# A change to a kernel

A Trainium2 kernel in raw Bass. Each change is traced through the code before it is run; then its result is given, and at the end why.

## The inputs

From the reference program:

~~~python
kernel_name = 'mk_gnn_resnorm_d2_gnn_r8_77a32c'
~~~

The reference program's inputs, by name, type and shape:

~~~text
x: float32 [6250, 128]
src: int32 [200000]
dst: int32 [200000]
edge_attr_128: float32 [200000, 128]
L0_gnn_msg_W1: float32 [384, 128]
L0_gnn_msg_b1: float32 [128]
L0_gnn_msg_W2: float32 [128, 128]
L0_gnn_msg_b2: float32 [128]
L0_gnn_upd_W1: float32 [256, 128]
L0_gnn_upd_b1: float32 [128]
L0_gnn_upd_W2: float32 [128, 128]
L0_gnn_upd_b2: float32 [128]
L0_gnn_ln_gamma: float32 [128]
L0_gnn_ln_beta: float32 [128]
L1_gnn_W1: float32 [256, 128]
L1_gnn_b1: float32 [128]
L1_gnn_W2: float32 [128, 128]
L1_gnn_b2: float32 [128]
~~~

## The kernel

This version passes the check below. Parts that the changes do not touch are left out, as marked.

~~~python
import numpy as np
import concourse.bass as bass
from concourse import mybir
from contextlib import ExitStack
F32, BF16, F16, I32 = mybir.dt.float32, mybir.dt.bfloat16, mybir.dt.float16, mybir.dt.int32
ALU = mybir.AluOpType
ACT = mybir.ActivationFunctionType
AX = mybir.AxisListType
N_NODES, N_EDGES, D = 6250, 200000, 128
P = 128
QT, GQ = 4, 7
GT = QT * GQ
GE = GT * P
GROUPS = -(-N_EDGES // GE)
TILES = GROUPS * GT
QUADS = GROUPS * GQ
EP = TILES * P
NB = -(-N_NODES // P)
NP_ = NB * P
NW = NP_ + P
SPREAD = -(-(EP - N_EDGES) // (NP_ - N_NODES))
W0 = 20
WIN = [(0, W0), (2, 10), (5, 12), (8, 12)]
AB = 25
A2 = 2 * AB
ROFF = [A2 * sum(w for _, w in WIN[:j]) for j in range(QT)]
# ... lines 27 to 32 stand in the diff
CH = 7
CHUNKS = NB // CH
CN = CH * P
HN = CN // 2
SW = D + 1
SWP = 132
EPS = 1e-5
SKIP = 8192
def bass_gnn_two_layers(nc, x_nm, xT, eT, src_pt, dst_pt, src_row, dst_row, dst_first, dst_last,
# ... lines 42 to 45 left out
    P_d = dram("P_d", (NP_, D), F32)
    Q_d = dram("Q_d", (NW, 3 * D), BF16)
    rel_d = dram("rel_d", (EP,), BF16)
    A_d = dram("A_d", (GROUPS, P, NB * P), BF16)
    acc_d = dram("acc_d", (NW, SWP), F32)
    x1_d = dram("x1_d", (NP_, D), F32)
    deg_d = dram("deg_d", (NP_,), F32)
    rdeg_d = dram("rdeg_d", (NP_,), F32)
    with ExitStack() as top:
        def sem(name, ctx=top):
            return ctx.enter_context(nc.semaphore(name))
        def sb(name, shape, dt=F32, ctx=top):
            return ctx.enter_context(nc.sbuf_tensor(name, shape, dt))
        sumT = sb("sumT", [P, NW])
        deg = sb("deg", [P, NW])
        flag = sb("flag", [1, 1], I32)
        offs = sb("offs", [1, QUADS], I32)
        gbase = sb("gbase", [1, GROUPS], I32)
# ... lines 64 to 69 stand in the diff
        eps_col = sb("eps_col", [P, 1])
        u1a, wagg, bagg, u2 = sb("u1a", [P, D]), sb("wagg", [P, D]), sb("bagg", [1, D]), sb("u2", [P, D])
        ub1_sb, ub2bc, gbc, bbc = sb("ub1_sb", [P, 1]), sb("ub2bc", [P, D]), sb("gbc", [P, D]), sb("bbc", [P, D])
        with ExitStack() as both:
# ... lines 74 to 81 stand in the diff
            i_in = [sem(f"i_in{k}") for k in range(2)]
            names = locals()
            run_parts(nc, (build_prepare, build_edges), ("", ""), lambda n: sem(n, both), names)
        with ExitStack() as ctx:
            build_nodes(nc, ctx, lambda n: sem(n, ctx), lambda n, s, d=F32: sb(n, s, d, ctx), locals())
# ... lines 87 to 109 left out
        @block.vector
        def _(dve):
            for part in parts:
                part["vector"](dve)
def build_prepare(nc, ctx, sem, sb, v):
# ... lines 115 to 120 stand in the diff
    b1bc = sb("b1bc", [P, D])
    RP, RQ = 98, 4
    RC = RQ * QT * P
    R_i, RB_i, relR = sb("R_i", [RP, RC + 1], I32), sb("RB_i", [RP, RQ], I32), sb("relR", [RP, RC], BF16)
    falls = sb("falls", [RP, RC], BF16)
# ... lines 126 to 132 stand in the diff
    PR, QR = 4, 4
    Pst = [sb(f"Pst{i}", [P, CH, D]) for i in range(PR)]
    qf = [sb(f"qf{i}", [P, CH, D]) for i in range(2)]
    qr = [sb(f"qr{i}", [P, CH, D]) for i in range(2)]
    Qst = [sb(f"Qst{i}", [P, CH, 3, D], BF16) for i in range(QR)]
    zeros = sb("zeros", [P, 3 * D], BF16)
    ps_p, ps_q = ([ctx.enter_context(nc.psum_tensor(f"ps_{n}{i}", [P, 8, D], F32)) for i in range(2)] for n in "pq")
    w_in, b_in, t_in, r_in, s_in = sem("w_in"), sem("b_in"), sem("t_in"), sem("rows_in"), sem("s_in")
    u_in, wt, flag_ready, weights_ready = sem("u_in"), sem("wt"), sem("flag_ready"), sem("weights_ready")
    x_in = [sem(f"x_in{i}") for i in range(CHUNKS)]
    made, dv, p_mm, q_mm, p_out, q1_out, q2_out, r_out, q3_out, qf_out = (
        sem(n) for n in ("made", "dv", "p_mm", "q_mm", "p_out", "q1_out", "q2_out", "r_out", "q3_out", "qf_out"))
    rel_ready, bad_ready, bad_sum, st_z, st_r = (
        sem(n) for n in ("rel_ready", "bad_ready", "bad_sum", "st_z", "st_r"))
    st_p = [sem(f"st_p{i}") for i in range(PR)]
    st_q = [sem(f"st_q{i}") for i in range(QR)]
    def sync(sp):
        sp.dma_start(wab[:], v["mW1"][0:2 * D, :].rearrange("(c k) n -> k c n", c=2)).then_inc(w_in, 16)
        sp.dma_start(b1bc[:], v["mb1"].partition_broadcast(P)).then_inc(b_in, 16)
# ... lines 152 to 154 left out
        rows = v["dst_row"]
        sp.dma_start(R_i[:], bass.AP(rows.tensor, rows.offset, [[RC, RP], [1, RC + 1]])).then_inc(r_in, 16)
# ... lines 157 to 161 left out
        for to, a in ((v["ub2bc"], v["ub2"]), (v["gbc"], v["gamma"]), (v["bbc"], v["beta"])):
            sp.dma_start(to[:], a.partition_broadcast(P)).then_inc(u_in, 16)
        sp.wait_ge(made, 5)
        sp.dma_start(Q_d[NP_:NW, :], zeros[:]).then_inc(st_z, 16)
# ... lines 166 to 169 left out
        sp.wait_ge(rel_ready, 1)
        sp.dma_start(rel_d.rearrange("(r c) -> r c", c=RC), relR[:]).then_inc(st_r, 16)
        for c in range(CHUNKS):
            sp.wait_ge(q3_out, c + 1)
            sp.dma_start(Q_d[c * CN:(c + 1) * CN, :].rearrange("(p j) n -> p j n", j=CH),
# ... lines 175 to 181 stand in the diff
                sp.dma_start(v["first_i0"][:], v["dst_first"][0:GT].partition_broadcast(P)).then_inc(v["i_in"][0], 16)
    def gpsimd(pool):
        pool.iota(pid_i[:], [[0, 1]], base=0, channel_multiplier=1).then_inc(made, 1)
        pool.iota(iota[:], [[1, 1000]], base=0, channel_multiplier=0, allow_small_or_imprecise_dtypes=True).then_inc(made, 1)
# ... lines 186 to 191 stand in the diff
        pool.memset(v["deg"][0:1, :], 0.0).then_inc(made, 1)
        pool.wait_ge(made, 6)
        for m in (ident, identb):
            pool.affine_select(out=m[:], in_=m[:], compare_op=ALU.not_equal, fill=1.0, base=0,
                               pattern=[[-1, P]], channel_multiplier=1).then_inc(made, 1)
# ... lines 197 to 199 left out
        for c in range(GT):
            q, t = divmod(c, QT)
            pool.indirect_dma_start(v["gath"][:, q, t * D:(t + 1) * D], None, P_d,
                                    bass.IndirectOffsetOnAxis(ap=v["src_i"][0][:, c:c + 1], axis=0)).then_inc(v["g_in"][q], 16)
    def tensor(pe):
        pe.wait_ge(w_in, 16)
        def table(c, half):
            ps, done, free = ((ps_p, p_mm, p_out), (ps_q, q_mm, qf_out))[half]
# ... lines 208 to 210 left out
            for j in range(CH):
                nodes = xT_sb[:, c * CN:(c + 1) * CN].rearrange("k (p j) -> k j p", j=CH)[:, j, :]
                last = nc.tensor.matmul(ps[c % 2][:, j, :], nodes, wab[:, half, :], start=True, stop=True)
# ... lines 214 to 217 left out
        for half in range(2):
            for c in range(2, CHUNKS):
                table(c, half)
        pe.wait_ge(u_in, 160)
        pe.wait_ge(made, 8)
        nc.tensor.matmul(ps_p[1][:, 0, :], mw2[:], ident[:], is_transpose=True, start=True, stop=True).then_inc(wt, 1)
# ... lines 224 to 230 left out
    def scalar(act):
        firsts, lasts = v["dst_first"], v["dst_last"]
        with nc.allow_non_contiguous_dma(reason="one word for each quad"):
            act.dma_start(RB_i[:], firsts[0:TILES].rearrange("(r q t) -> r q t", q=RQ, t=QT)[:, :, 0]).then_inc(r_in, 16)
        act.dma_start(F_i[:], bass.AP(firsts.tensor, firsts.offset, [[GT, GROUPS], [1, GT + 1]])).then_inc(t_in, 16)
        act.dma_start(L_i[:], lasts.rearrange("(g t) -> g t", t=GT)).then_inc(t_in, 16)
        act.dma_start(F1_i[:], firsts[0:TILES].rearrange("(a t) -> a t", a=1)).then_inc(t_in, 16)
        act.dma_start(v["src_i"][0][:], v["src_pt"][:, 0:GT]).then_inc(s_in, 16)
        def copy_p(c):
# ... lines 240 to 242 left out
            nc.scalar.activation(Pst[c % PR][:], ps_p[c % 2][:, 0:CH, :], ACT.Copy).then_inc(p_out, 1)
        def first_part(c):
# ... lines 245 to 247 left out
            nc.scalar.activation(Qst[c % QR][:, :, 0, :], qf[c % 2][:], ACT.Copy).then_inc(q1_out, 1)
        def second_part(c):
            act.wait_ge(r_out, c + 1)
            nc.scalar.activation(Qst[c % QR][:, :, 1, :], qr[c % 2][:], ACT.Copy).then_inc(q2_out, 1)
# ... lines 252 to 264 left out
        nc.scalar.activation(mw2T[:], ps_p[1][:, 0, :], ACT.Copy).then_inc(wt, 1)
        act.wait_ge(wt, 3)
        nc.scalar.activation(v["wagg"][:], ps_p[1][:, 1, :], ACT.Copy)
        nc.scalar.activation(v["bagg"][:], ps_p[1][0:1, 2, :], ACT.Copy).then_inc(weights_ready, 1)
    def vector(dve):
        n = [0]
        def link(ins):
            n[0] += 1
            ins.then_inc(dv, 1)
            dve.wait_ge(dv, n[0])
        V = nc.vector
        def checks():
            link(V.memset(bad1[:], 0.0))
            V.memset(bad[:], 0.0)
            dve.wait_ge(r_in, 32)
            rows4 = lambda t: t.rearrange("p (q e) -> p q e", q=RQ)
            V.tensor_tensor(rows4(relR[:]), rows4(R_i[:, 0:RC]),
                            RB_i[:].unsqueeze(2).broadcast_to([RP, RQ, QT * P]), ALU.subtract).then_inc(rel_ready, 1)
            link(V.tensor_tensor(falls[:], R_i[:, 0:RC], R_i[:, 1:RC + 1], ALU.is_gt))
            V.reduce_sum(bad1[0:RP, 0:1], falls[:], AX.X)
            dve.wait_ge(t_in, 48)
            F = F_i[:, 0:GT]
            q3 = lambda t: t.rearrange("p (q t) -> p q t", t=QT)
            Fq = q3(F)[:, :, 0:1].broadcast_to([GROUPS, GQ, QT])
            V.tensor_tensor(q3(dF[:]), q3(F), Fq, ALU.subtract)
            link(V.tensor_tensor(q3(dL[:]), q3(L_i[:]), Fq, ALU.subtract))
            for j, (w0, w) in enumerate(WIN):
                V.tensor_scalar(q3(bad[:, 0, :])[:, :, j], q3(dF[:])[:, :, j], float(w0), None, ALU.is_lt)
                V.tensor_scalar(q3(bad[:, 1, :])[:, :, j], q3(dL[:])[:, :, j], float(w0 + w - 1), None, ALU.is_gt)
            last = V.tensor_tensor(bad[:, 2, :], F_i[:, 1:GT + 1], F, ALU.is_le)
            link(last)
            off = q3(F)[:, :, 0]
            V.tensor_tensor(dF[:, 0:GQ], off, F_i[:, 0:1].broadcast_to([GROUPS, GQ]), ALU.subtract)
# ... lines 298 to 303 stand in the diff
            V.reduce_sum(bad1[0:GROUPS, 1:2], bad[:].rearrange("p a t -> p (a t)"), AX.X).then_inc(bad_ready, 1)
# ... lines 305 to 315 stand in the diff
            if i == 2:
                checks()
            if i < CHUNKS:
                dve.wait_ge(q_mm, i + 1)
                if i >= 2:
                    dve.wait_ge(r_out, i - 1)
                V.tensor_tensor(qf[i % 2][:], ps_q[i % 2][:, 0:CH, :],
                                b1bc[:].unsqueeze(1).broadcast_to([P, CH, D]), ALU.add).then_inc(qf_out, 1)
            if 1 <= i <= CHUNKS:
# ... lines 325 to 328 left out
                V.tensor_tensor(qr[c % 2][:], qf[c % 2][:], Qst[c % QR][:, :, 0, :], ALU.subtract).then_inc(r_out, 1)
            if i >= 2:
                c = i - 2
                dve.wait_ge(q2_out, c + 1)
                V.tensor_tensor(Qst[c % QR][:, :, 2, :], qr[c % 2][:], Qst[c % QR][:, :, 1, :], ALU.subtract).then_inc(q3_out, 1)
# ... lines 334 to 346 left out
def build_edges(nc, ctx, sem, sb, v):
    flag, offs, gbase, qbase, force_general = v["flag"], v["offs"], v["gbase"], v["qbase"], v["force_general"]
    pid, ident, identb, iota, wc = v["pid"], v["ident"], v["identb"], v["iota"], v["wc"]
    sumT, deg = v["sumT"], v["deg"]
    gath, src_i, g_in = v["gath"], v["src_i"], v["g_in"]
# ... lines 352 to 388 stand in the diff
        with eng.Fori(0, (GROUPS - 2) // 2) as i:
            group(i, 1)
            group(i + 1, 0)
# ... lines 392 to 411 stand in the diff
                         counts[k][:, 0:NB, :].rearrange("p a d -> p (a d)")).then_inc(c_out[k], 16)
# ... lines 413 to 425 stand in the diff
            for g in (GROUPS - 2, GROUPS - 1):
                store(g, g % 2)
            for k in range(2):
                sp.wait_ge(c_out[k], 16 * (GROUPS // 2))
        fork(sp, flag, fast, gen["sync"], force_general)
    def gpsimd(pool):
        v["settled"](pool)
        turn = sem("turn")
        def group(half, k):
            g = 2 * half + k
            pool.wait_ge(s_in[k], 16 * (half + k))
            pool.sem_inc(turn, 1)
            for q in range(GQ):
                pool.wait_ge(pre_add, (g - 1) * GQ + q + 1)
                pool.sem_inc(turn, 1)
                for t in range(QT):
                    c = q * QT + t
                    pool.indirect_dma_start(
                        gath[:, q, t * D:(t + 1) * D], None, v["P_d"],
                        bass.IndirectOffsetOnAxis(ap=src_i[k][:, c:c + 1], axis=0)).then_inc(g_in[q], 16)
        def fast():
            loop(pool, lambda: None, group, lambda: group(GROUPS // 2 - 1, 1))
        fork(pool, flag, fast, gen["gpsimd"], force_general)
    def vector(dve):
        v["settled"](dve)
        V = nc.vector
        def make_keys(half, k, first=False):
            g = 2 * half + k
            if not (first and k == 0):
                dve.wait_ge(s_in[k], 16 * (half + k))
            dve.wait_ge(i_in[k], 32 * (half + 1))
            D3 = dst_i[k][:]
            Fg = first_i[k][:, 0:1].broadcast_to([P, GT])
            Fq = first_i[k][:].rearrange("p (q t) -> p q t", t=QT)[:, :, 0:1].broadcast_to([P, GQ, QT])
            V.tensor_tensor(rel_g[k][:], D3, Fg, ALU.subtract)
            V.tensor_tensor(rel_q[:].rearrange("p (q t) -> p q t", t=QT), D3.rearrange("p (q t) -> p q t", t=QT),
                            Fq, ALU.subtract)
            V.tensor_scalar(blk_i[:], src_i[k][:], 7, None, ALU.arith_shift_right)
            V.tensor_scalar(low_i[:], src_i[k][:], P - 1, None, ALU.bitwise_and).then_inc(dv, 1)
            dve.wait_ge(dv, g + 1)
            V.tensor_copy(low[k][:], low_i[:])
# ... lines 467 to 494 stand in the diff
            last.then_inc(onehots, 1)
        def add(s, q, k, g, first=False):
            x = (k + q) % 2
            dve.wait_ge(pre_mm, s + 1)
            dve.wait_ge(g_in[q], 16 * QT * (g + 1))
            if not first:
# ... lines 501 to 511 stand in the diff
            nxt = (half, 1) if k == 0 else (half + 1, 0)
# ... lines 513 to 537 stand in the diff
            add_sums(GROUPS - 1, 1)
        fork(dve, flag, fast, gen["vector"], force_general)
    def tensor(pe):
        v["settled"](pe)
        T = nc.tensor
        def products(s, q, k, half, first=False):
# ... lines 544 to 558 stand in the diff
            pe.wait_ge(onehots, s + 1)
            if not first:
                pe.wait_ge(cnt_copy, s - 1)
            for b in range(2):
                o = ps_cnt[x][:, b, 0:AB * W0].rearrange("p (a d) -> p a d", d=W0)
                for j, (w0, w) in enumerate(WIN):
                    r = edgeK[x][:, ROFF[j] + b * AB * w:ROFF[j] + (b + 1) * AB * w].rearrange("p (a d) -> p a d", d=w)
                    last = T.matmul(o[:, :, w0:w0 + w], edgeL[x][:, j, :], r, start=(j == 0),
                                    stop=(j == QT - 1 and q == 0))
            if q > 0:
                pe.wait_ge(carried, g * (GQ - 1) + q)
                for b in range(2):
                    o = ps_cnt[x][:, b, 0:AB * W0].rearrange("p (a d) -> p a d", d=W0)
                    last = T.matmul(o[:, :, 0:1], identb[:], carry[x][:, b * AB:(b + 1) * AB].unsqueeze(2),
                                    start=False, stop=True)
            last.then_inc(cnt_mm, 1)
# ... lines 575 to 590 stand in the diff
                s = g * GQ + q
                if q < GQ - 1:
                    products(s + 1, q + 1, k, half, first and q == 0)
                elif not last:
                    half1, k1 = (half, 1) if k == 0 else (half + 1, 0)
                    products(s + 1, 0, k1, half1)
                sums(s, q, k, g, first)
                if q < GQ - 1:
# ... lines 599 to 613 stand in the diff
        A = nc.scalar
        act_turn = sem("act_turn")
        def copy_counts(s, q, k, g, off, off_next):
            x = (k + q) % 2
            if q == 0:
                act.wait_ge(prepared, g + 1)
            act.wait_ge(cnt_mm, s + 1)
            act.sem_inc(act_turn, 1)
            A.activation(counts[k][:].rearrange("p (b a) d -> p b a d", b=2)[:, :, :, bass.ds(off, W0)],
                         ps_cnt[x][:, :, 0:AB * W0].rearrange("p b (a d) -> p b a d", d=W0),
                         ACT.Copy).then_inc(cnt_copy, 1)
            if q < GQ - 1:
                act.wait_ge(cnt_copy, s + 1)
                act.sem_inc(act_turn, 1)
                A.activation(carry[1 - x][:].unsqueeze(2), counts[k][:, :, bass.ds(off_next, 1)],
                             ACT.Copy).then_inc(carried, 1)
        def activate(s, q, k, first):
            x = (k + q) % 2
            act.wait_ge(pre_add, s + 1)
# ... lines 633 to 643 stand in the diff
                         for q in range(1, GQ)]
            for q in range(GQ):
# ... lines 646 to 657 stand in the diff
    bad = eng.value_load(flag[0:1, 0:1], min_val=0, max_val=1)
    if force_general is None:
        fast()
        return
    with eng.If(bad == (2 if force_general else 0)):
# ... lines 663 to 665 left out
def general_path(nc, ctx, sem, sb, v, layer, e_buf, ps_a, ps_b):
    ident, wc, acc_d = v["ident"], v["wc"], v["acc_d"]
    L = f"{layer}"
# ... lines 669 to 671 left out
    before = sb("g_before" + L, [P, P])
# ... lines 673 to 676 left out
    rows = sb("g_rows" + L, [P, D])
    q_rows = sb("g_q_rows" + L, [P, 3 * D], BF16)
    old = sb("g_old" + L, [P, SWP])
    new = sb("g_new" + L, [P, SWP])
    hm = sb("g_h" + L, [P, SWP])
    back = sb("g_back" + L, [P, SWP])
    ld = {n: sem(f"g_ld_{n}" + L) for n in ("e", "src", "dst", "dsts")}
    ga = {n: sem(f"g_ga_{n}" + L) for n in ("rows", "q", "old")}
# ... lines 685 to 688 left out
    def sync(sp):
# ... lines 690 to 695 left out
        with sp.Fori(0, TILES) as t:
            sp.wait_ge(done, t + 1)
            if layer == 0:
                sp.dma_start(e_buf[:, 0:P], v["eT"][:, bass.ds(t * P, P)]).then_inc(ld["e"], 16)
            with nc.allow_non_contiguous_dma(reason="one index for each partition"):
                sp.dma_start(src_c[:], v["src_row"][bass.ds(t * P, P)].rearrange("(p a) -> p a", a=1)).then_inc(ld["src"], 16)
                sp.dma_start(dst_c[:], v["dst_row"][bass.ds(t * P, P)].rearrange("(p a) -> p a", a=1)).then_inc(ld["dst"], 16)
            sp.dma_start(dst_r[:], v["dst_row"][bass.ds(t * P, P)].partition_broadcast(P)).then_inc(ld["dsts"], 16)
        sp.wait_ge(done, TILES + 1)
        with sp.Fori(0, NB) as b:
            sp.wait_ge(bc, b + 1)
            sp.dma_start(back[:], acc_d[bass.ds(b * P, P), :]).then_inc(bk, 16)
    def gpsimd(pool):
# ... lines 709 to 712 left out
        pool.affine_select(out=before[:], in_=before[:], compare_op=ALU.is_ge, fill=1.0, base=0,
                           pattern=[[1, P]], channel_multiplier=-1).then_inc(mk, 1)
        table = v["P_d"] if layer == 0 else v["x1_d"]
        at = lambda c: bass.IndirectOffsetOnAxis(ap=c, axis=0)
        pool.wait_ge(zr, 16 * (NW // P + layer))
        pool.sem_inc(done, 1)
        with pool.Fori(0, TILES) as t:
            pool.wait_ge(ld["src"], 16 * (t + 1))
            pool.wait_ge(ld["dst"], 16 * (t + 1))
            pool.sem_inc(turn, 1)
            if layer == 0:
                pool.indirect_dma_start(rows[:], None, table, at(src_c[:, 0:1])).then_inc(ga["rows"], 16)
                pool.indirect_dma_start(q_rows[:], None, v["Q_d"], at(dst_c[:, 0:1])).then_inc(ga["q"], 16)
            else:
                pool.indirect_dma_start(hm[:, 0:D], None, table, at(src_c[:, 0:1])).then_inc(ga["rows"], 16)
            pool.indirect_dma_start(old[:], None, acc_d, at(dst_c[:, 0:1])).then_inc(ga["old"], 16)
            pool.wait_ge(vm, DVE_STEPS * (t + 1))
            pool.sem_inc(turn, 1)
# ... lines 731 to 733 left out
            pool.sem_inc(done, 1)
    def vector(dve):
        V = nc.vector
        dve.wait_ge(mk, 2)
        with dve.Fori(0, TILES) as t:
            k = [0]
            def link(ins):
                k[0] += 1
                ins.then_inc(vm, 1)
                dve.wait_ge(vm, DVE_STEPS * t + k[0])
# ... lines 744 to 746 left out
            link(V.tensor_copy(dst_f[:], dst_c[:]))
            link(V.tensor_scalar(same[:], dst_r[:], dst_f[:, 0:1], None, ALU.is_equal))
            link(V.tensor_tensor(tmp[:], same[:], before[:], ALU.mult))
            link(V.reduce_sum(dup[:], tmp[:], AX.X))
            link(V.tensor_scalar(dup[:], dup[:], 1.0, float(SKIP), ALU.min, ALU.mult))
            link(V.tensor_tensor(row_to[:], dup[:], dst_f[:], ALU.add))
            dve.wait_ge(ga["old"], 16 * (t + 1))
            if layer == 0:
                dve.wait_ge(ga["rows"], 16 * (t + 1))
                dve.wait_ge(ga["q"], 16 * (t + 1))
                dve.wait_ge(pm, 2 * t + 1)
                V.tensor_tensor(tmp[:], ps_a[:, 0:D], rows[:], ALU.add).then_inc(sm, 1)
                for part in range(3):
                    dve.wait_ge(sm, 4 * t + part + 1)
                    V.tensor_tensor(tmp[:], tmp[:], q_rows[:, part * D:(part + 1) * D], ALU.add).then_inc(sm, 1)
# ... lines 762 to 764 left out
            V.tensor_tensor(new[:, 0:SW], ps_b[:, 0:SW], old[:, 0:SW], ALU.add).then_inc(vm, 1)
    def scalar(act):
        act.sem_inc(bc, 1)
# ... lines 768 to 771 left out
        with act.Fori(0, NB) as b:
            act.wait_ge(pm, (2 - layer) * TILES + b + 1)
            last = nc.scalar.activation(v["sumT"][:, bass.ds(b * P, P)], ps_a[:, 0:P], ACT.Copy)
            if layer == 0:
                last = nc.scalar.activation(v["deg"][0:1, bass.ds(b * P, P)], ps_a[0:1, P:2 * P], ACT.Copy)
            last.then_inc(bc, 1)
    def tensor(pe):
        T = nc.tensor
        with pe.Fori(0, TILES) as t:
            if layer == 0:
                pe.wait_ge(ld["e"], 16 * (t + 1))
                T.matmul(ps_a[:, 0:D], e_buf[:, 0:P], wc[:], start=True, stop=True).then_inc(pm, 1)
                pe.wait_ge(bt, t + 1)
            else:
                pe.wait_ge(ga["rows"], 16 * (t + 1))
            pe.wait_ge(vm, DVE_STEPS * t + DVE_STEPS - 1)
            T.matmul(ps_b[:, 0:SW], same[:], hm[:, 0:SW], start=True, stop=True).then_inc(pm, 1)
        with pe.Fori(0, NB) as b:
            pe.wait_ge(bk, 16 * (b + 1))
            T.matmul(ps_a[:, 0:P], back[:, 0:D], ident[:], is_transpose=True, start=True, stop=True)
            T.matmul(ps_a[0:1, P:2 * P], back[:, D:SW], ident[:], start=True, stop=True).then_inc(pm, 1)
            pe.wait_ge(bc, b + 2)
    return dict(sync=sync, gpsimd=gpsimd, vector=vector, scalar=scalar, tensor=tensor, bc=bc)
def build_nodes(nc, ctx, sem, sb, v):
    x1 = sb("x1", [P, NB, D])
    x1T = sb("x1T", [P, NP_])
# ... lines 798 to 804 left out
def blocks(c):
    return slice(c * CH, (c + 1) * CH)
def load_chunk(ap, c):
    return ap[c * CN:(c + 1) * CN, :].rearrange("(j p) n -> p j n", p=P)
def row_stats(V, link, z, st, mv, c):
    for j in range(c * CH, (c + 1) * CH):
        last = V.bn_stats(st[:, j % CH, :], z[:, j, :])
    link(last)
    for j in range(c * CH, (c + 1) * CH):
        last = V.bn_aggr(mv[:, j, :], st[:, j % CH, :])
# ... lines 815 to 817 left out
def scale_shift(V, link, sd, mv, rs, shift, c):
    link(V.reciprocal(rs[:, blocks(c)], sd[:, blocks(c)]))
    return V.scalar_tensor_tensor(shift[:, blocks(c)], mv[:, blocks(c), 0], -1.0, rs[:, blocks(c)], ALU.mult, ALU.mult)
def update_0(nc, ctx, sem, sb, v):
    sumT, deg, ident = v["sumT"], v["deg"], v["ident"]
# ... lines 823 to 845 left out
    stat1, x_norm, x_hi, x_lo, t_mm, t_cp, dv, dg_io, dg_ready = (
        sem(f"u0_{n}") for n in ("stat1", "x_norm", "x_hi", "x_lo", "t_mm", "t_cp", "dv", "dg_io", "dg_ready"))
    def sync(sp):
        for c in range(CHUNKS):
# ... lines 850 to 856 left out
            if c == 2:
                sp.dma_start(v["deg_d"].rearrange("(a n) -> a n", a=1), deg[0:1, 0:NP_]).then_inc(dg_io, 16)
# ... lines 859 to 864 left out
                sp.dma_start(v["b2bc"][:], v["b2"].partition_broadcast(P)).then_inc(v["l1_in"], 16)
        if v["force_general"] is not True:
            with sp.If(sp.value_load(v["flag"][0:1, 0:1], min_val=0, max_val=1) == 0):
# ... lines 868 to 871 left out
    def transpose(pe, c):
        T = nc.tensor
# ... lines 874 to 876 left out
        for j in range(CH):
            last = T.matmul(ps_t[:, j // 4, (j % 4) * D:(j % 4 + 1) * D], x1[:, c * CH + j, :], ident[:],
                            is_transpose=True, start=True, stop=True)
        last.then_inc(t_mm, 1)
    def tensor(pe):
        T = nc.tensor
        def hidden(c):
            if c >= 2:
                pe.wait_ge(h_act, c - 1)
            cols = [slice(c * CN + i * HN, c * CN + (i + 1) * HN) for i in range(2)]
            for i in range(2):
                T.matmul(ps_h[c % 2][:, i, 0:HN], wagg[:], sumT[:, cols[i]], start=True, stop=False)
                T.matmul(ps_h[c % 2][:, i, 0:HN], bagg[:], deg[0:1, cols[i]], start=False, stop=False)
            pe.wait_ge(xT_in[c % 2], 16 * (c // 2 + 1))
            for i in range(2):
                last = T.matmul(ps_h[c % 2][:, i, 0:HN], u1a[:], xT_c[c % 2][:, i * HN:(i + 1) * HN], start=False, stop=True)
# ... lines 893 to 911 left out
    def scalar(act):
        A = nc.scalar
        for i in range(CHUNKS + 4):
            if i < CHUNKS:
# ... lines 916 to 918 left out
                A.activation(hT_c[i % 2][:], ps_h[i % 2][:, :, 0:HN], ACT.Silu, bias=ub1[:, 0:1]).then_inc(h_act, 1)
# ... lines 920 to 931 left out
            if i >= 4:
                c = i - 4
                act.wait_ge(x_norm, c + 1)
                A.activation(x1h[:, blocks(c), 0, :], x1[:, blocks(c), :], ACT.Copy).then_inc(x_hi, 1)
                act.wait_ge(t_mm, c + 1)
                A.activation(x1T[:, c * CN:c * CN + 4 * P], ps_t[:, 0, :], ACT.Copy)
                A.activation(x1T[:, c * CN + 4 * P:(c + 1) * CN], ps_t[:, 1, 0:3 * P], ACT.Copy).then_inc(t_cp, 1)
    def gpsimd(pool):
# ... lines 940 to 942 left out
        for i in range(CHUNKS + 4):
            if i < CHUNKS:
# ... lines 945 to 948 left out
                G.tensor_tensor(x_c[i % R][:], x_c[i % R][:], bc(ub2bc), ALU.add).then_inc(x_ready, 1)
            if 1 <= i <= CHUNKS:
                c = i - 1
                pool.wait_ge(norm1, c + 1)
                G.tensor_tensor(z[:, blocks(c), :], z[:, blocks(c), :], bc(gbc), ALU.mult).then_inc(scaled, 1)
            if i >= 4:
                c = i - 4
                pool.wait_ge(x_hi, c + 1)
                G.tensor_tensor(x1h[:, blocks(c), 1, :], x1[:, blocks(c), :], x1h[:, blocks(c), 0, :], ALU.subtract).then_inc(x_lo, 1)
    def vector(dve):
        V = nc.vector
        n = [0]
        def link(ins):
            n[0] += 1
            ins.then_inc(dv, 1)
            dve.wait_ge(dv, n[0])
        for i in range(CHUNKS + 3):
            if 1 <= i <= CHUNKS:
                dve.wait_ge(sd_ok[0], i)
                scale_shift(V, link, sd[0], mv[0], rs[0], shift, i - 1).then_inc(stat1, 1)
            if i < CHUNKS:
# ... lines 970 to 973 left out
                V.tensor_tensor(z[:, i * CH + 4:(i + 1) * CH, :], ps_y[:, 1, 0:3 * D].rearrange("p (j n) -> p j n", n=D),
                                x_c[i % R][:, 4:CH, :], ALU.add).then_inc(z_add, 1)
                dve.wait_ge(z_add, i + 1)
                row_stats(V, link, z, st, mv[0], i).then_inc(var_ok[0], 1)
            if 2 <= i < CHUNKS + 2:
                c = i - 2
                dve.wait_ge(scaled, c + 1)
                V.tensor_tensor(z[:, blocks(c), :], z[:, blocks(c), :], xbeta[c % RB][:], ALU.add).then_inc(added, 1)
# ... lines 982 to 984 left out
                row_stats(V, link, z, st, mv[1], c).then_inc(var_ok[1], 1)
# ... lines 986 to 998 left out
def sums_1(nc, ctx, sem, sb, v):
    RING = 4
    A_c = [v["A_c0"]] + [sb(f"A_c{r}", [P, NB * P], BF16) for r in range(1, RING)]
    sumT, gbase, x1h = v["sumT"], v["gbase"], v["x1h"]
# ... lines 1003 to 1010 left out
    def load_rdeg(sp):
        sp.wait_ge(v["h_mm"], CHUNKS)
        sp.dma_start(v["deg"][:, 0:NP_], v["rdeg_d"].partition_broadcast(P)).then_inc(v["rdeg_in"], 16)
# ... lines 1014 to 1020 left out
    def sync(sp):
        def fast():
# ... lines 1023 to 1029 left out
            with sp.Fori(0, GROUPS // RING - 1) as i:
                for r in range(RING):
                    g = RING * i + r
                    sp.wait_ge(agg_mm, g + 1)
                    sp.dma_start(A_c[r][:], v["A_d"][bass.ds(g + RING, 1), :, :].rearrange("a p c -> (a p) c")).then_inc(a_in[r], 16)
        fork(sp, v["flag"], fast, general("sync"), v["force_general"])
    def tensor(pe):
        def group(i, r, first=False):
# ... lines 1038 to 1049 left out
        def fast():
# ... lines 1051 to 1055 left out
            pe.wait_ge(agg_add, GROUPS + 1)
# ... lines 1057 to 1061 left out
    def vector(dve):
        def fast():
            dve.wait_ge(v["h_mm"], CHUNKS)
            nc.vector.memset(sumT[:], 0.0).then_inc(agg_add, 1)
            with dve.Fori(0, GROUPS // RING) as i:
                for r in range(RING):
                    g = RING * i + r
                    base = dve.value_load(gbase[0:1, bass.ds(g, 1)], min_val=0, max_val=NP_ - 1)
                    dve.wait_ge(agg_mm, g + 1)
                    dve.wait_ge(agg_add, g + 1)
                    nc.vector.tensor_tensor(sumT[:, bass.ds(base, GW)], ps[r][:, 0:GW], sumT[:, bass.ds(base, GW)],
                                            ALU.add).then_inc(agg_add, 1)
# ... lines 1074 to 1076 left out
    def gpsimd(pool):
# ... lines 1078 to 1080 left out
        fork(pool, v["flag"], lambda: pool.wait_ge(agg_add, GROUPS + 1), all_sums, v["force_general"])
    return dict(sync=sync, tensor=tensor, scalar=scalar, gpsimd=gpsimd, vector=vector)
def update_1(nc, ctx, sem, sb, v):
    sumT, rdeg = v["sumT"], v["deg"]
# ... lines 1085 to 1092 left out
    dv, scaled, h_mm, h_act, y_mm, z_add, var_ok, sd_ok, stat, normed, stored = (
        sem(f"u1_{n}") for n in ("dv", "scaled", "h_mm", "h_act", "y_mm", "z_add", "var_ok", "sd_ok", "stat", "normed",
# ... lines 1095 to 1100 left out
    def gpsimd(pool):
        pool.wait_ge(v["rdeg_in"], 16)
        for c in range(CHUNKS):
            cols = slice(c * CN, (c + 1) * CN)
            nc.gpsimd.tensor_tensor(sumT[:, cols], sumT[:, cols], rdeg[:, cols], ALU.mult).then_inc(scaled, 1)
    def tensor(pe):
        T = nc.tensor
        pe.wait_ge(v["l1_in"], 64)
        def hidden(c, half):
# ... lines 1110 to 1113 left out
            for i in range(2):
                cols = slice(c * CN + i * HN, c * CN + (i + 1) * HN)
# ... lines 1116 to 1152 left out
    def vector(dve):
        V = nc.vector
        n = [0]
        def link(ins):
            n[0] += 1
            ins.then_inc(dv, 1)
            dve.wait_ge(dv, n[0])
        def finish(c):
            dve.wait_ge(sd_ok, c + 1)
            scale_shift(V, link, sd, mv, rs, shift, c).then_inc(stat, 1)
        for c in range(CHUNKS):
# ... lines 1164 to 1172 left out
            row_stats(V, link, z, st, mv, c).then_inc(var_ok, 1)
# ... lines 1174 to 1209 left out
~~~

## The check

Each version is built for the chip and then run in the instruction-level simulator with its race detector on. The run must end, and the outputs must be finite and agree with the reference within bounds. A version can fail by a data race, a semaphore race, a deadlock, NaN or inf, wrong values, a read of memory that it has not written, or a refusal by the build. The simulator fills memory that was never written with NaN and refuses most reads of bytes that still belong to an earlier tile. The race detector takes semaphore waits and drains, with what follows from them, as order. Queue order serves between TensorE's matmuls and transposes, except in the row-tile case below; on another engine it does not order a compute instruction's write after an earlier compute instruction's read, whatever the distance. It also counts as data races, when nothing orders them, two engines on one PSUM bank and 32-partition quadrant, reads included; two matmuls from different row tiles of one tiling mode into one bank and quadrant; and two Pool instructions in which different Q7 cores both read or both write the same 16 partitions, the cores being counted from each operand's start partition. A wait on an engine's compute instruction covers its earlier compute instructions. Most reads of SBUF or PSUM bytes last written under another tensor's name are refused, padding included.

## Change 1, to the kernel above

~~~diff
--- before.py
+++ after.py
@@ -27,6 +27,8 @@
 RCOLS = ROFF[-1] + A2 * WIN[-1][1]
 GW = 120
 QW = 32
+WN = 40
+NLO = [max(0, 16 * q - 10) for q in range(GQ)]
 KQ = 3 * QW
 LASTQ = P - W0
 CLEARED = 96
@@ -64,6 +66,8 @@
         qbase = sb("qbase", [1, QUADS], I32)
         ident = sb("ident", [P, P])
         identb = sb("identb", [P, P], BF16)
+        zrow = sb("zrow", [1, 2 * P], BF16)
+        onesb = sb("onesb", [P, P], BF16)
         pid_i, pid = sb("pid_i", [P, 1], I32), sb("pid", [P, 1])
         iota = sb("iota", [P, 1000], F16)
         wc = sb("wc", [P, D])
@@ -74,8 +78,8 @@
             gath = sb("gath", [P, GQ, QT * D], F32, both)
             src_i = [sb(f"src_i{k}", [P, GT], I32, both) for k in range(2)]
             eT0 = sb("eT0", [P, GE], F32, both)
-            rel_b = sb("rel_b", [KQ, GE], BF16, both)
-            r_in = sem("r_in")
+            rel_b0 = sb("rel_b0", [KQ, GE], BF16, both)
+            r_in = [sem(f"r_in{k}", both) for k in range(2)]
             dst_i0, first_i0 = sb("dst_i0", [P, GT], I32, both), sb("first_i0", [P, GT], I32, both)
             g_in = [sem(f"g_in{q}") for q in range(GQ)]
             e_in = [sem(f"e_in{k}") for k in range(2)]
@@ -115,6 +119,7 @@
     P_d, Q_d, rel_d = v["P_d"], v["Q_d"], v["rel_d"]
     pid_i, pid, ident, identb, iota = v["pid_i"], v["pid"], v["ident"], v["identb"], v["iota"]
     flag, offs, gbase, qbase = v["flag"], v["offs"], v["gbase"], v["qbase"]
+    zrow, onesb = v["zrow"], v["onesb"]
     wab = sb("wab", [P, 2, D])
     mw2, mw2T, u1b, mb2c = sb("mw2", [P, D]), sb("mw2T", [P, D]), sb("u1b", [P, D]), sb("mb2c", [P, 1])
     xT_sb = sb("xT_sb", [P, NP_])
@@ -126,7 +131,7 @@
     F_i, L_i = sb("F_i", [GROUPS, GT + 1], I32), sb("L_i", [GROUPS, GT], I32)
     F1_i = sb("F1_i", [1, TILES], I32)
     dF, dL = sb("dF", [GROUPS, GT]), sb("dL", [GROUPS, GT])
-    bad = sb("bad", [GROUPS, 5, GT])
+    bad = sb("bad", [GROUPS, 6, GT])
     bad1 = sb("bad1", [P, 2])
     ones_col = sb("ones_col", [P, 1])
     orow = sb("orow", [1, QUADS])
@@ -175,7 +180,7 @@
                          Qst[c % QR][:].rearrange("p j t n -> p j (t n)")).then_inc(st_q[c % QR], 16)
             if c == 1:
                 sp.wait_ge(st_r, 16)
-                sp.dma_start(v["rel_b"][:], rel_d[0:GE].partition_broadcast(KQ)).then_inc(v["r_in"], 16)
+                sp.dma_start(v["rel_b0"][:], rel_d[0:GE].partition_broadcast(KQ)).then_inc(v["r_in"][0], 16)
             if c == 3:
                 sp.dma_start(v["eT0"][:], v["eT"][:, 0:GE]).then_inc(v["e_in"][0], 16)
                 sp.dma_start(v["dst_i0"][:], v["dst_pt"][:, 0:GT]).then_inc(v["i_in"][0], 16)
@@ -186,6 +191,8 @@
         pool.memset(ident[:], 0.0).then_inc(made, 1)
         pool.memset(identb[:], 0.0).then_inc(made, 1)
         pool.memset(zeros[:], 0.0).then_inc(made, 1)
+        pool.memset(zrow[:], 0.0)
+        pool.memset(onesb[:], 1.0)
         pool.memset(v["eps_col"][:], EPS)
         pool.memset(ones_col[:], 1.0)
         pool.memset(v["sumT"][:], 0.0)
@@ -298,6 +305,14 @@
             V.tensor_tensor(dL[:, 1:GQ], off[:, 1:GQ], off[:, 0:GQ - 1], ALU.subtract)
             link(V.tensor_tensor(dL[:, GQ:GQ + 1], L_i[:, GT - 1:GT], F_i[:, 0:1], ALU.subtract))
             V.tensor_scalar(bad[:, 3, 1:GQ], dL[:, 1:GQ], float(W0 - 1), None, ALU.is_gt)
+            V.tensor_tensor(dL[:, 2 * GQ:3 * GQ], q3(L_i[:])[:, :, QT - 1], F_i[:, 0:1].broadcast_to([GROUPS, GQ]),
+                            ALU.subtract).then_inc(dv, 1)
+            n[0] += 1
+            dve.wait_ge(dv, n[0])
+            for q in range(GQ):
+                V.tensor_scalar(bad[:, 5, q:q + 1], dF[:, q:q + 1], float(NLO[q]), None, ALU.is_lt)
+                V.tensor_scalar(bad[:, 5, GQ + q:GQ + q + 1], dL[:, 2 * GQ + q:2 * GQ + q + 1], float(NLO[q] + WN - 1), None,
+                                ALU.is_gt)
             V.tensor_scalar(bad[:, 4, 0:1], dL[:, GQ:GQ + 1], float(GW - 1), None, ALU.is_gt)
             V.tensor_scalar(bad[:, 4, 1:2], dF[:, GQ - 1:GQ], float(LASTQ), None, ALU.is_gt)
             link(V.tensor_scalar(bad[:, 4, 2:3], dF[:, GQ - 1:GQ], float(CLEARED - W0), None, ALU.is_lt))
@@ -305,11 +320,13 @@
             F1 = F1_i[:].rearrange("p (g q t) -> p g q t", q=GQ, t=QT)[:, :, :, 0]
             link(V.tensor_tensor(orow[:].rearrange("p (g q) -> p g q", q=GQ), F1,
                                  F1[:, :, 0:1].broadcast_to([1, GROUPS, GQ]), ALU.subtract))
-            V.tensor_scalar(offs[:], orow[:], 0.0, float(LASTQ), ALU.max, ALU.min)
+            link(V.tensor_scalar(offs[:], orow[:], 0.0, float(LASTQ), ALU.max, ALU.min))
             V.tensor_scalar(gbase[:], F1[:, :, 0], 0.0, float(NP_ - 1), ALU.max, ALU.min)
-            V.tensor_scalar(qbase[:].rearrange("p (g q) -> p g q", q=GQ), F1, 0.0, float(NP_ - 1), ALU.max, ALU.min)
+            link(V.tensor_scalar(orow[:].rearrange("p (g q) -> p g q", q=GQ), F1, 0.0, float(NP_ - 1), ALU.max, ALU.min))
+            V.tensor_scalar(qbase[:], orow[:], 3.0, None, ALU.mult)
         dve.wait_ge(made, 1)
-        link(V.tensor_scalar(pid_i[:], pid_i[:], QW - 1, None, ALU.bitwise_and))
+        link(V.tensor_scalar(pid_i[:], pid_i[:], 171.0, None, ALU.mult))
+        link(V.tensor_scalar(pid_i[:], pid_i[:], 9, None, ALU.arith_shift_right))
         V.tensor_copy(pid[:], pid_i[:])
         dve.wait_ge(b_in, 16)
         for i in range(CHUNKS + 2):
@@ -352,37 +369,38 @@
     eT = [v["eT0"], sb("eT1", [P, GE])]
     dst_i = [v["dst_i0"], sb("dst_i1", [P, GT], I32)]
     first_i = [v["first_i0"], sb("first_i1", [P, GT], I32)]
-    nodeE = [sb(f"nodeE{k}", [KQ, GE], BF16) for k in range(2)]
+    rel_b = [v["rel_b0"], sb("rel_b1", [KQ, GE], BF16)]
+    nodeE = [sb(f"nodeE{k}", [KQ, QT * P], BF16) for k in range(2)]
     Qw = [sb(f"Qw{k}", [KQ, GQ, D], BF16) for k in range(2)]
     rel_g = [sb(f"rel_g{k}", [P, GT]) for k in range(2)]
     rel_q = sb("rel_q", [P, GT])
     blk_i, low_i = sb("blk_i", [P, GT], I32), sb("low_i", [P, GT], I32)
     key = [sb(f"key{k}", [P, GT]) for k in range(2)]
     low = [sb(f"low{k}", [P, GT]) for k in range(2)]
-    edgeN = [sb(f"edgeN{k}", [P, QT, P]) for k in range(2)]
+    edgeN = [sb(f"edgeN{k}", [P, QT, WN]) for k in range(2)]
+    edgeB = [sb(f"edgeB{k}", [P, QT, WN], BF16) for k in range(2)]
     edgeL = [sb(f"edgeL{k}", [P, QT, P], BF16) for k in range(2)]
     edgeK = [sb(f"edgeK{k}", [P, RCOLS], BF16) for k in range(2)]
     pre = [sb(f"pre{k}", [P, QT * D]) for k in range(2)]
-    h = [sb(f"h{k}", [P, QT, D + 2]) for k in range(2)]
+    h = [sb(f"h{k}", [P, QT, D]) for k in range(2)]
     counts = [sb(f"counts{k}", [P, A2, P], BF16) for k in range(2)]
     carry = [sb(f"carry{k}", [P, A2], BF16) for k in range(2)]
-    sumS = sb("sumS", [P, SWP])
     ps_pre = [ctx.enter_context(nc.psum_tensor(f"ps_pre{k}", [P, QT * D], F32)) for k in range(2)]
     ps_cnt = [ctx.enter_context(nc.psum_tensor(f"ps_cnt{k}", [P, 2, 512], F32)) for k in range(2)]
     ps_sum = [ctx.enter_context(nc.psum_tensor(f"ps_sum{k}", [P, 512], F32)) for k in range(2)]
-    TR = 2 * P
-    e_in, i_in, r_in, rel_b = v["e_in"], v["i_in"], v["r_in"], v["rel_b"]
+    zrow, onesb = v["zrow"], v["onesb"]
+    e_in, i_in, r_in = v["e_in"], v["i_in"], v["r_in"]
     s_in = [sem(f"s_in{k}") for k in range(2)]
     q_in = [sem(f"q_in{k}") for k in range(2)]
     c_out = [sem(f"c_out{k}") for k in range(2)]
     prepared = sem("prepared")
+    nodes = sem("nodes")
     onehots = sem("onehots")
     pre_mm, cnt_mm, sum_mm = sem("pre_mm"), sem("cnt_mm"), sem("sum_mm")
     pre_add, silu, cnt_copy = sem("pre_add"), sem("silu"), sem("cnt_copy")
     carried = sem("carried")
-    sum_copy, sum_tr, sum_add = sem("sum_copy"), sem("sum_tr"), sem("sum_add")
+    sum_add = sem("sum_add")
     dv = sem("key_parts")
-    h_ones = sem("h_ones")
     gen = general_path(nc, ctx, sem, sb, v, 0, eT[0], ps_pre[0], ps_sum[0])
     def loop(eng, first, group, last):
         first()
@@ -392,20 +410,19 @@
         last()
     def sync(sp):
         v["settled"](sp)
+        Q3 = v["Q_d"].rearrange("r (t n) -> (r t) n", t=3)
         def load_window(g, k):
             for q in range(GQ):
-                base = sp.value_load(qbase[0:1, bass.ds(g * GQ + q, 1)], min_val=0, max_val=NP_ - 1)
-                rows = v["Q_d"][bass.ds(base, QW), :].rearrange("r (t n) -> t r n", t=3)
-                for t in range(3):
-                    sp.dma_start(Qw[k][t * QW:(t + 1) * QW, q, :], rows[t]).then_inc(q_in[k], 16)
+                base = sp.value_load(qbase[0:1, bass.ds(g * GQ + q, 1)], min_val=0, max_val=3 * NP_ - 3)
+                sp.dma_start(Qw[k][:, q, :], Q3[bass.ds(base, KQ), :]).then_inc(q_in[k], 16)
         def load(g, k):
             sp.dma_start(src_i[k][:], v["src_pt"][:, bass.ds(g * GT, GT)]).then_inc(s_in[k], 16)
             sp.dma_start(dst_i[k][:], v["dst_pt"][:, bass.ds(g * GT, GT)]).then_inc(i_in[k], 16)
             sp.dma_start(first_i[k][:], v["dst_first"][bass.ds(g * GT, GT)].partition_broadcast(P)).then_inc(i_in[k], 16)
             load_window(g, k)
             sp.dma_start(eT[k][:], v["eT"][:, bass.ds(g * GE, GE)]).then_inc(e_in[k], 16)
-        def load_rel(g):
-            sp.dma_start(rel_b[:], v["rel_d"][bass.ds(g * GE, GE)].partition_broadcast(KQ)).then_inc(r_in, 16)
+        def load_rel(g, k):
+            sp.dma_start(rel_b[k][:], v["rel_d"][bass.ds(g * GE, GE)].partition_broadcast(KQ)).then_inc(r_in[k], 16)
         def store(g, k):
             sp.wait_ge(cnt_copy, g * GQ + GQ)
             sp.dma_start(v["A_d"][bass.ds(g, 1), :, :].rearrange("a p c -> (a p) c"),
@@ -413,13 +430,12 @@
         def fast():
             load_window(0, 0)
             load(1, 1)
-            sp.wait_ge(prepared, 1)
-            load_rel(1)
+            load_rel(1, 1)
             with sp.Fori(0, (GROUPS - 2) // 2) as i:
                 for k in range(2):
                     g = 2 * i + k
-                    sp.wait_ge(prepared, g + 2)
-                    load_rel(g + 2)
+                    sp.wait_ge(nodes, g * GQ + GQ)
+                    load_rel(g + 2, k)
                     sp.wait_ge(sum_mm, g * GQ + GQ)
                     load(g + 2, k)
                     store(g, k)
@@ -467,28 +483,30 @@
             kq, bq, rq = (t[:].rearrange("p (q t) -> p q t", t=QT) for t in (key[k], blk_i, rel_q))
             for j, (w0, w) in enumerate(WIN):
                 V.scalar_tensor_tensor(kq[:, :, j], bq[:, :, j], float(w), rq[:, :, j], ALU.mult, ALU.add)
-        def expand(k, cols):
-            return V.tensor_scalar(nodeE[k][:, cols], rel_b[:, cols], pid[0:KQ, 0:1], None, ALU.is_equal)
-        def expand_first(half, k, early=False):
-            g = 2 * half + k
-            if not early:
-                dve.wait_ge(pre_mm, (g - 1) * GQ)
-            dve.wait_ge(r_in, 16 * (g + 1))
-            expand(k, slice(0, GE // 2))
-        def expand_rest(half, k, early=False):
-            expand(k, slice(GE // 2, GE))
+        def clear(half, k, early=False):
             if not early:
                 dve.wait_ge(c_out[k], 16 * half)
             V.memset(counts[k][:, :, CLEARED:P], 0.0).then_inc(prepared, 1)
+        def expand(s, q, k, half, first=False):
+            x = (k + q) % 2
+            if q == 0:
+                dve.wait_ge(r_in[k], 16 * (half + 1))
+            if not first:
+                dve.wait_ge(pre_mm, s - 1)
+            V.tensor_scalar(nodeE[x][:], rel_b[k][:, q * QT * P:(q + 1) * QT * P], pid[0:KQ, 0:1], None,
+                            ALU.is_equal).then_inc(nodes, 1)
         def hots(s, q, k, first=False):
             x = (k + q) % 2
             if not first:
                 dve.wait_ge(sum_mm, s - 1)
                 dve.wait_ge(cnt_mm, s - 1)
             c = slice(q * QT, (q + 1) * QT)
-            io = iota[:, 0:P].unsqueeze(1).broadcast_to([P, QT, P])
-            V.tensor_tensor(edgeN[x][:], io, rel_g[k][:, c].unsqueeze(2).broadcast_to([P, QT, P]), ALU.is_equal)
-            V.tensor_tensor(edgeL[x][:], io, low[k][:, c].unsqueeze(2).broadcast_to([P, QT, P]), ALU.is_equal)
+            io = iota[:, NLO[q]:NLO[q] + WN].unsqueeze(1).broadcast_to([P, QT, WN])
+            rel = rel_g[k][:, c].unsqueeze(2).broadcast_to([P, QT, WN])
+            V.tensor_tensor(edgeN[x][:], io, rel, ALU.is_equal)
+            V.tensor_tensor(edgeB[x][:], io, rel, ALU.is_equal)
+            for j in range(QT):
+                V.tensor_scalar(edgeL[x][:, j, :], iota[:, 0:P], low[k][:, q * QT + j:q * QT + j + 1], None, ALU.is_equal)
             for j, (w0, w) in enumerate(WIN):
                 last = V.tensor_scalar(edgeK[x][:, ROFF[j]:ROFF[j] + A2 * w], iota[:, w0:w0 + A2 * w],
                                        key[k][:, q * QT + j:q * QT + j + 1], None, ALU.is_equal)
@@ -501,11 +519,11 @@
                 dve.wait_ge(silu, s - 1)
             V.tensor_tensor(pre[x][:], ps_pre[x][:], gath[:, q, :], ALU.add).then_inc(pre_add, 1)
         def add_sums(g, k):
-            dve.wait_ge(sum_tr, g + 2)
+            dve.wait_ge(sum_mm, (g + 1) * GQ)
             dve.wait_ge(sum_add, g + 1)
             base = dve.value_load(gbase[0:1, bass.ds(g, 1)], min_val=0, max_val=NP_ - 1)
-            V.tensor_tensor(sumT[:, bass.ds(base, P)], ps_sum[k][:, TR:TR + P], sumT[:, bass.ds(base, P)], ALU.add)
-            V.tensor_tensor(deg[0:1, bass.ds(base, P)], ps_sum[k][0:1, TR + P:TR + 2 * P], deg[0:1, bass.ds(base, P)],
+            V.tensor_tensor(sumT[:, bass.ds(base, P)], ps_sum[k][:, 0:P], sumT[:, bass.ds(base, P)], ALU.add)
+            V.tensor_tensor(deg[0:1, bass.ds(base, P)], ps_sum[k][0:1, P:2 * P], deg[0:1, bass.ds(base, P)],
                             ALU.add).then_inc(sum_add, 1)
         def group(half, k, first=False, last=False):
             g = 2 * half + k
@@ -513,25 +531,27 @@
             for q in range(GQ):
                 s = g * GQ + q
                 add(s, q, k, g, first and q < 2)
+                if q < GQ - 2:
+                    expand(s + 2, q + 2, k, half)
+                elif not last:
+                    expand(s + 2, q + 2 - GQ, nxt[1], nxt[0])
                 if q < GQ - 1:
                     hots(s + 1, q + 1, k, first and q == 0)
                 elif not last:
                     dve.wait_ge(prepared, g + 2)
                     hots(s + 1, 0, 1 - k)
-                if not last and q in (2, 3, 4):
-                    if q == 2:
-                        make_keys(*nxt)
-                    else:
-                        (expand_first, expand_rest)[q - 3](*nxt, early=first)
-                if q == 5 and not first:
+                if not last and q == 2:
+                    make_keys(*nxt)
+                if not last and q == 3:
+                    clear(*nxt, early=first)
+                if q == 1 and not first:
                     add_sums(g - 1, 1 - k)
         def fast():
-            for k in range(2):
-                V.memset(h[k][:, :, D:D + 2], 1.0).then_inc(h_ones, 1)
             dve.sem_inc(sum_add, 1)
             make_keys(0, 0, first=True)
-            expand_first(0, 0, early=True)
-            expand_rest(0, 0, early=True)
+            clear(0, 0, early=True)
+            expand(0, 0, 0, 0, True)
+            expand(1, 1, 0, 0, True)
             dve.wait_ge(prepared, 1)
             hots(0, 0, 0, True)
             loop(dve, lambda: group(0, 0, first=True), group, lambda: group(GROUPS // 2 - 1, 1, last=True))
@@ -544,15 +564,15 @@
             x = (k + q) % 2
             if q == 0:
                 pe.wait_ge(e_in[k], 16 * (half + 1))
-                pe.wait_ge(q_in[k], 3 * GQ * 16 * (half + 1))
-                pe.wait_ge(prepared, 2 * half + k + 1)
+                pe.wait_ge(q_in[k], GQ * 16 * (half + 1))
+            pe.wait_ge(nodes, s + 1)
             if not first:
                 pe.wait_ge(pre_add, s - 1)
             for t in range(QT):
                 e0 = (q * QT + t) * P
                 o = ps_pre[x][:, t * D:(t + 1) * D]
                 T.matmul(o, eT[k][:, e0:e0 + P], wc[:], start=True, stop=False)
-                last = T.matmul(o, nodeE[k][:, e0:e0 + P], Qw[k][:, q, :], start=False, stop=True)
+                last = T.matmul(o, nodeE[x][:, t * P:(t + 1) * P], Qw[k][:, q, :], start=False, stop=True)
             last.then_inc(pre_mm, 1)
         def count(s, q, k, g, first=False):
             x = (k + q) % 2
@@ -575,16 +595,17 @@
         def sums(s, q, k, g, first=False):
             x = (k + q) % 2
             pe.wait_ge(silu, s + 1)
-            if q == 0 and not first:
-                pe.wait_ge(sum_add, g)
+            if q == 0:
+                if not first:
+                    pe.wait_ge(sum_add, g)
+                T.matmul(ps_sum[k][:, 0:2 * P], zrow[:, 0:P], zrow[:], start=True, stop=True)
+            cols = slice(NLO[q], NLO[q] + WN)
             for t in range(QT):
-                last = T.matmul(ps_sum[k][:, 0:SW], edgeN[x][:, t, :], h[x][:, t, 0:SW],
-                                start=(q == 0 and t == 0), stop=(q == GQ - 1 and t == QT - 1))
+                T.matmul(ps_sum[k][:, cols], h[x][:, t, :], edgeN[x][:, t, :], start=False, stop=True, skip_group_check=True)
+            for t in range(QT):
+                last = T.matmul(ps_sum[k][:, P + NLO[q]:P + NLO[q] + WN], onesb[:], edgeB[x][:, t, :], start=False, stop=True,
+                                skip_group_check=True)
             last.then_inc(sum_mm, 1)
-        def transpose_sums(g, k):
-            pe.wait_ge(sum_copy, g + 1)
-            T.matmul(ps_sum[k][:, TR:TR + P], sumS[:, 0:D], ident[:], is_transpose=True, start=True, stop=True)
-            T.matmul(ps_sum[k][0:1, TR + P:TR + 2 * P], sumS[:, D:SW], ident[:], start=True, stop=True).then_inc(sum_tr, 1)
         def group(half, k, first=False, last=False, second=False):
             g = 2 * half + k
             for q in range(GQ):
@@ -599,15 +620,10 @@
                     count(s + 1, q + 1, k, g, first and q == 0)
                 elif not last:
                     count(s + 1, 0, k1, g + 1)
-                if q == 1 and not first:
-                    transpose_sums(g - 1, 1 - k)
         def fast():
-            pe.sem_inc(sum_tr, 1)
-            pe.wait_ge(h_ones, 2)
             products(0, 0, 0, 0, True)
             count(0, 0, 0, 0, True)
             loop(pe, lambda: group(0, 0, first=True), group, lambda: group(GROUPS // 2 - 1, 1, last=True))
-            transpose_sums(GROUPS - 1, 1)
         fork(pe, flag, fast, gen["tensor"], force_general)
     def scalar(act):
         v["settled"](act)
@@ -633,11 +649,6 @@
             if not first:
                 act.wait_ge(sum_mm, s - 1)
             A.activation(h[x][:, :, 0:D], pre[x][:].rearrange("p (t n) -> p t n", n=D), ACT.Silu).then_inc(silu, 1)
-        def copy_sums(g, k, first):
-            act.wait_ge(sum_mm, (g + 1) * GQ)
-            if not first:
-                act.wait_ge(sum_tr, g + 1)
-            A.activation(sumS[:, 0:SW], ps_sum[k][:, 0:SW], ACT.Copy).then_inc(sum_copy, 1)
         def group(half, k, first=False, last=False):
             g = 2 * half + k
             off = [0] + [act.value_load(offs[0:1, bass.ds(g * GQ + q, 1)], min_val=0, max_val=LASTQ)
@@ -646,12 +657,8 @@
                 s = g * GQ + q
                 activate(s, q, k, first and q < 2)
                 copy_counts(s, q, k, g, off[q], off[q + 1] if q < GQ - 1 else None)
-                if q == 1 and not first:
-                    copy_sums(g - 1, 1 - k, False)
         def fast():
-            act.wait_ge(h_ones, 2)
             loop(act, lambda: group(0, 0, first=True), group, lambda: group(GROUPS // 2 - 1, 1, last=True))
-            copy_sums(GROUPS - 1, 1, False)
         fork(act, flag, fast, gen["scalar"], force_general)
     return dict(sync=sync, tensor=tensor, scalar=scalar, gpsimd=gpsimd, vector=vector)
 def fork(eng, flag, fast, general, force_general):
~~~

### Trace

1. Hunks in order.
   - Constants `WN = 40` and `NLO` = [0, 6, 22, 38, 54, 70, 86].
   - New SBUF `zrow` [1,256] and `onesb` [128,128], both bf16.
   - `rel_b` becomes `rel_b0`, and `r_in` becomes two semaphores.
   - `bad` grows from 5 to 6 rows.
   - The prefetch of `rel_b0` is renamed.
   - Two Pool memsets are added without an increment.
   - `checks` gains tests in row 5 and uses `dL[:, 14:21]`. `orow` is reused, and `qbase` is scaled by 3.
   - `pid` becomes p*171>>9.
   - Edge buffers: `rel_b1` is added, `nodeE` shrinks to one quad, `edgeN` to 40 columns, `edgeB` is added, `sumS` and its semaphores go, and `nodes` is added.
   - Sync: one window DMA per quad, and `load_rel(g, k)`.
   - Vector: `clear`, a per-quad `expand`, new `hots`, and `add_sums` reading columns 0:256.
   - Tensor: `sums` transposed, with a zeroing matmul.
   - Scalar: `copy_sums` goes.

2. Who writes `zrow` and `onesb` before PE reads them? Pool's memsets come after the fifth `made` increment and before the `deg` memset, which is the sixth. PE executes `pe.wait_ge(made, 8)` in the prepare part, so an increment after these memsets is awaited. Closed.

3. `checks`. `dL[:, 2*GQ:3*GQ]` is columns 14..20 of 28. Its earlier readers are the `bad[:, 1, :]` tests, and `link(last)` stands between. The write increments `dv`, `n[0]` is bumped and the wait follows, so the readers are ordered. `dF[:, 0:GQ]` is written before the `link` on `dL[:, GQ:GQ+1]`. `bad[:, 5, 0:14]` is written before the linked `bad[:, 4, 2:3]`, so `reduce_sum` is covered. The rest of row 5 comes from `V.memset(bad[:], 0.0)`.

4. `orow` is written, linked, read by `offs` (now linked), overwritten under a link, then read by `qbase`. The write after the read has a wait. Values are integers up to 18813, exact in fp32. `qbase` max is 3*6271 = 18813 = `3 * NP_ - 3`. The window ends at 18813+96 = 18909, below 3*6400 = 19200 rows. In bounds.

5. Does the window layout match the one-hots? `Q3` turns row r, part t into row 3r+t, so partition p of `Qw` holds node p//3, part p%3. `pid` = (171p)>>9: p=2 gives 342>>9 = 0, p=3 gives 513>>9 = 1, p=95 gives 16245>>9 = 31. That equals p//3 for p < 96, and only `pid[0:KQ]` is read. Both integer steps are linked. Three partitions match each edge and add the three bf16 parts. Consistent.

6. `NLO` range. `iota[:, 86:126]` is inside 1000, and output columns end at 126 and 254. A quad has 512 edges, about 16 nodes at mean degree 32, so quad q starts near 16q. The window covers 16q-10 to 16q+29 for q ≥ 1. If a draw left it, row 5 of `bad` selects the general path, so the sum would not silently lose edges.

7. `nodeE` ring. x = (k+q)%2 equals s%2, since s = 7g+q and g has parity k. `expand(s)` waits `pre_mm >= s-1`, which is products(s-2), the last reader of that slot. First trip: expand(0) and expand(1) run without it, and group 0 q=0 runs expand(2) with `pre_mm >= 1`. Middle: g=3, q=5 runs expand(28, 0, k=0, half=2), `r_in[0] >= 48`. That is loads for groups 0, 2, 4: correct. Last: group 55 has `last`, and expands stop at s = 391, giving 392 `nodes`. PE waits `nodes >= s+1`. Closed.

8. `rel_b` ring. `load_rel(1, 1)` has lost its `prepared` wait, but writes a fresh slot 1. As the prepare and edge parts may share space, earlier use is for `v["settled"](sp)` to cover; its body is left out, and `load(1, 1)` just before also writes edge buffers behind it. In the loop, `sp.wait_ge(nodes, g * GQ + GQ)` precedes overwriting `rel_b[k]`: all seven readers of group g have finished. `rel_d` is complete, as sync waited `st_r >= 16`. Each `r_in[k]` has one DMA in flight at a time.

9. `q_in[k]`: seven DMAs per group, 112 per trip, wait `GQ * 16 * (half + 1)`. The next load of that slot follows `sum_mm >= 7g+7`, after all products of g. Only the full count is awaited. Closed.

10. Does `hots` still protect its buffers? It waits `sum_mm >= s-1` and `cnt_mm >= s-1`, so sums(s-2), reader of `edgeN` and `edgeB`, and count(s-2), reader of `edgeL` and `edgeK`, are done. `rel_g[1-k]` is rewritten by `make_keys` at q=2 of g. Its last reader is hots(7g-1), seen through `onehots` by PE and returned by the `cnt_mm >= 7g+1` wait of hots(7g+2). `make_keys` results are read after `prepared >= g+2`, whose increment in `clear` (q=3) follows them on the same engine. `clear` waits `c_out[k] >= 16*half`, so the store has read `counts[k]`.

11. PSUM. `ps_sum[k]` is one 2 KiB bank. The zeroing matmul has K=1, M=128, N=256, bf16, `start=True`. The Trainium skill's PSUM page says such a matmul clears the bits of the whole bank and overwrites its output, so columns 0:256 become zero with bits set. The later `start=False` matmuls then add at their columns. `h[x][:, t, :]` transposed times `edgeN` gives [128 features, 40 nodes] directly; both are fp32. `onesb` times `edgeB` gives the count in every row, and row 0 is read. Are K=1 and K=128 different row tiles of one mode? Both start at partition 0 and differ in size, so they are not distinct row tiles of one mode, and the TensorE page has matmuls completing in program order.

12. Bank sharing between engines. `add_sums(g-1)` waits `sum_mm >= 7g`, after the last sums of g-1, while PE is in the other bank. PE reenters that bank at g+1 after `sum_add >= g+1`; the count starts at 1 and add_sums(g-1) makes it g+1. Group 1 waits `sum_add >= 1`, met by `sem_inc`. ScalarE no longer touches this bank. The columns beyond the used ones are zero, not stale. Closed.

13. Deadlock around the new order? PE products(s+1) needs expand(s+1), at DVE step s-1, which needs products(s-1). At DVE step 7g+1, add_sums(g-1) needs sums(7g-1); that needs silu(7g-1) and pre_add(7g-1), both earlier. PE sums(7g) needs add_sums(g-2), at DVE step 7(g-1)+1. Sync's wait on `nodes` for g is met at DVE step 7g+4, and expand(7g+7) at step 7g+5 needs load_rel(g+1), issued in the pass for group g-1 (for g = 0 before the loop). No cycle.

14. Removed waits. `h_ones` went with its memsets on DVE and its waits on PE and ACT. `sum_tr` and `sum_copy` went from all three engines. `h` has no unwritten column: 0:D is the whole row.

15. Space. Top is 62212 bytes, the shared part 36288, and prepare 104488: 202988 of about 212,800, before padding. The edge part shrinks, since `nodeE` loses 12288 and `rel_b1` adds 7168. The nodes part grows by 768 at the top; its total cannot be formed.

16. Legality. `edgeL` uses a [P,1] fp32 scalar like `edgeK`. `skip_group_check` is a builder option whose acceptance no printed line shows.

17. Weighing. No step ended in a failure. The riskiest new access is the zeroing matmul over `ps_sum[k]`, closed by `pe.wait_ge(sum_add, g)`; next is the overwrite of `rel_b[k]`, closed by the wait on `nodes`. What remains open is unseen: `settled`, the nodes part's space and the acceptance of `skip_group_check`. The forecast is a pass.

Verdict before the run: it passes the check (chance of passing: 83 in 100).

### Result

The version passed the check. It also gave the right result on a Trainium2 chip.

## Why change 1 passed

A near version failed with a data race:

~~~text
RaceCondition: Single-core race (core 0)
READ(low0) without proper synchronization with prior op WRITE(low0) which is DVE instruction #74, but this READ is only synchronized with DVE instructions through #73.
Prior Instruction I-3413 : DVE TensorCopy wait:S[key_parts]>=1 out=[dt.float32@low0_set:[[28, 128], [1, 28]]] in=[dt.int32@low_i_set:[[28, 128], [1, 28]]] 
[cut]
~~~

From that version to this one:

~~~diff
--- before.py
+++ after.py
@@ -539,4 +539,5 @@
                     hots(s + 1, q + 1, k, first and q == 0)
                 elif not last:
+                    dve.wait_ge(prepared, g + 2)
                     hots(s + 1, 0, 1 - k)
                 if not last and q == 2:
@@ -552,4 +553,5 @@
             expand(0, 0, 0, 0, True)
             expand(1, 1, 0, 0, True)
+            dve.wait_ge(prepared, 1)
             hots(0, 0, 0, True)
             loop(dve, lambda: group(0, 0, first=True), group, lambda: group(GROUPS // 2 - 1, 1, last=True))
@@ -563,5 +565,5 @@
             if q == 0:
                 pe.wait_ge(e_in[k], 16 * (half + 1))
-                pe.wait_ge(q_in[k], 3 * GQ * 16 * (half + 1))
+                pe.wait_ge(q_in[k], GQ * 16 * (half + 1))
             pe.wait_ge(nodes, s + 1)
             if not first:
@@ -597,5 +599,5 @@
                 if not first:
                     pe.wait_ge(sum_add, g)
-                T.matmul(ps_sum[k][:, 0:2 * P], zrow[:, 0:P], zrow[:], start=True, stop=False)
+                T.matmul(ps_sum[k][:, 0:2 * P], zrow[:, 0:P], zrow[:], start=True, stop=True)
             cols = slice(NLO[q], NLO[q] + WN)
             for t in range(QT):
~~~

The easiest place to break is the hand-over of `low[k]` inside VectorE. `make_keys` writes it with `V.tensor_copy(low[k][:], low_i[:])`; the new `hots` reads it as a [P,1] scalar in each `edgeL` comparison. The wait on `dv` before the copy covers the production of `low_i` and the VectorE compute instructions before it, not the copy.

The near version lacked `dve.wait_ge(prepared, 1)` before `hots(0, 0, 0, True)`. Its message fits: the unsynchronised write is DVE #74, the copy that waits `key_parts>=1` and so belongs to group 0, and order reaches only #73. The reader's instruction is cut off; it is likely the first `edgeL` `tensor_scalar`.

Here `clear` increments `prepared` on a memset issued after the copy, and a wait on a compute instruction covers its engine's earlier compute instructions. So `prepared >= 1` orders group 0, and `dve.wait_ge(prepared, g + 2)` orders the next group's keys before `hots(s + 1, 0, 1 - k)`. The near version lacked that later wait too, but the message printed is about group 0 only. The kernel before the change has both waits too.

The rule is the check's: waits and drains are order, and queue order on VectorE is not. The Trainium skill's VectorE page reports the hazard on the chip for consecutive instructions: a per-partition scalar read right after its write, with no wait, came back stale. It adds that one intervening VectorE instruction removes this, and several stand between the copy and `hots` here, so the page does not show that the near version would be wrong on the chip.

The trace in hindsight. The forecast was right. Step 10 decided it with "`make_keys` results are read after `prepared >= g+2`"; the first trip's `dve.wait_ge(prepared, 1)`, one of the two waits the near version lacked and the one its message points to, was not named, and step 17 ranked other accesses as riskiest.

Step 14 is false in "`sum_tr` and `sum_copy` went from all three engines": `sum_copy` was only incremented by ScalarE and awaited by TensorE; VectorE used only `sum_tr`.

Step 8 rested on the left-out `settled`; step 11's verdict on K=1 beside K=128 was partly a guess. The pass settles both for the checker, along with the nodes part's space and `skip_group_check`.

To carry over. When one-hot building on VectorE is reordered or turned to per-partition scalars, check for the first group and for later ones that a wait covers the instruction that wrote the scalar, not merely an earlier step of the same helper.
